# A change to a kernel

A Trainium2 kernel in raw Bass. Each change is traced through the code before it is run; then its result is given, and at the end why.

## The inputs

From the reference program:

~~~python
kernel_name = 'mk_prb_d1_jaxref_r4_3e92ba'
~~~

The reference program's inputs, by name, type and shape:

~~~text
L0_attn_u: float32 [16, 1024, 256]
L0_attn_in_proj_w: float32 [1156, 256]
L0_attn_conv_w: float32 [640, 4]
L0_attn_conv_b: float32 [640]
L0_attn_dt_bias: float32 [4]
L0_attn_A_log: float32 [4]
L0_attn_D: float32 [4]
L0_attn_x_norm_w: float32 [256]
L0_attn_x_norm_b: float32 [256]
L0_attn_rms_w: float32 [512]
L0_attn_out_proj_w: float32 [256, 512]
L0_ffn_w_gate: float32 [704, 256]
L0_ffn_w_up: float32 [704, 256]
L0_ffn_w_down: float32 [256, 704]
~~~

## The kernel

This version passes the check below. Parts that the changes do not touch are left out, as marked.

~~~python
from contextlib import ExitStack
import concourse.bass as bass
from concourse import mybir
F32 = mybir.dt.float32
F32R = mybir.dt.float32r
U32 = mybir.dt.uint32
ALU = mybir.AluOpType
ACT = mybir.ActivationFunctionType
AX = mybir.AxisListType
P = 128
TILES = 4
BLOCK = P * TILES
HALVES = 2
TAPS = 4
FP4 = 16
EPS = 1e-5
ROUND = 1.5 * 2.0 ** 22
EXPONENT = 0x7F800000
JUST_BELOW = 1.0 - 2.0 ** -24
SIXTH = 1.0 / 6.0
# ... lines 21 to 28 left out
    def __init__(self, sem, per, unit=1):
        self.sem, self.per, self.unit = sem, per, unit
        self.credit = per * unit
    def at(self, place, n=None):
        n = self.per - 1 if n is None else n
        return self.sem, place.count(self.per * self.unit, (self.per + n + 1) * self.unit)
# ... lines 35 to 44 left out
        self.before = list(self.per)
# ... lines 46 to 58 left out
        signal, ahead, n = self.read_by[self.order[b][i - 1]]
# ... lines 60 to 63 left out
def build(nc, u, in_proj_w, conv_w, conv_b, dt_bias, A_log, D_skip, x_norm_w, x_norm_b, rms_w,
          out_proj_w, w_gate, w_up, w_down, out):
    SEQS, LEN, DIM = u.shape
    INNER = out_proj_w.shape[1]
    HEADS = A_log.shape[0]
    FF = w_gate.shape[0]
    CONV = conv_w.shape[0]
    STATE = (CONV - INNER) // 2
    KT = DIM // P
    ZT = INNER // P
    XT = CONV // P
    assert LEN == HALVES * BLOCK and INNER == HEADS * P and HEADS == ZT and 2 * STATE == P
    MT = ZT + XT + 1
    DT0 = INNER + CONV
    FT = -(-FF // P)
    FR = FF - (FT - 1) * P
    FH = FF // 2
    WB = DIM // FP4
    HB = FF // FP4
    u_rows = u.rearrange("s (f t p) d -> s f p t d", p=P, t=TILES)
    out_rows = out.rearrange("s (f t p) d -> s f p t d", p=P, t=TILES)
    with ExitStack() as ctx:
        def sb(name, shape, dt=F32):
# ... lines 87 to 93 stand in the diff
        wdown_t = sb("wdown_t", [P, FT, DIM])
        wout_t = sb("wout_t", [P, ZT, DIM])
        ident = sb("ident", [P, P])
        upto = sb("upto", [P, P])
        after = sb("after", [P, P])
        ones = sb("ones", [P, P])
# ... lines 100 to 106 stand in the diff
        a_bc = sb("a_bc", [P, HEADS])
        dtb4 = sb("dtb4", [HEADS, 1])
        diag4 = sb("diag4", [HEADS, HEADS])
        dtb_bc = sb("dtb_bc", [P, HEADS])
        bias = sb("bias", [P, MT])
        bias_tap = sb("bias_tap", [P, XT])
        round_bias = sb("round_bias", [P, 1])
        nsq = sb("nsq", [P, MT + 2])
        u_in = sb("u_in", [P, 2, TILES, DIM])
        stats = sb("stats", [P, TILES, 6])
        mv = sb("mv", [P, TILES, 2])
        ve = sb("ve", [P, TILES])
        rstd1 = sb("rstd1", [P, TILES])
        ve2 = sb("ve2", [P, TILES])
        rstd2 = sb("rstd2", [P, TILES])
        rstd12 = sb("rstd12", [P, TILES])
        u2n = sb("u2n", [P, TILES, DIM])
        xv = sb("xv", [P, TILES * DIM])
        xn = xv[:, :].rearrange("p (t d) -> p t d", t=TILES)
        xe = sb("xe", [P, TILES * DIM])
        xs = sb("xs", [P, TILES * WB])
        xrs = sb("xrs", [P, TILES * WB])
        u2t = [sb("u2t_hi", [P, KT, BLOCK], F32R), sb("u2t_lo", [P, KT, BLOCK], F32R)]
        xqt = [sb("xqt_hi", [P, KT, BLOCK], F32R), sb("xqt_lo", [P, KT, BLOCK], F32R)]
        dtr = sb("dtr", [P, TILES * HEADS])
# ... lines 132 to 146 left out
        before = sb("before", [P, XT, TAPS - 1])
# ... lines 148 to 165 left out
        hs = sb("hs", [P, 2, HB])
        hrs = sb("hrs", [P, 2, HB])
        ht = sb("ht", [P, 2, FT, P])
        att_flat = att[:, :, :, :].rearrange("p a h i -> p (a h i)")
        xdt_flat = xdt[:, :, :, :].rearrange("p a h i -> p (a h i)")
# ... lines 171 to 177 stand in the diff
            jobs.append((name, turns[0]))
            turns.append(turns.pop(0))
        def ffn_jobs(t):
            for j in range(2):
                job("gate", t, j)
# ... lines 183 to 252 left out
        readers, reads = [], [0, 0]
# ... lines 254 to 259 left out
        def signal(name, per, unit=1):
            return Signal(sem(name), per, unit)
# ... lines 262 to 264 left out
        consts_done = sem("consts_done")
        norm_in = sem("norm_in")
        norm_root = sem("norm_root")
# ... lines 268 to 270 left out
        waited = sem("waited")
        moved = [sem("moved_by_dve"), sem("moved_by_act")]
        weight_hi = sem("weight_hi")
        loaded = signal("loaded", 1, 16)
        stored = signal("stored", 1, 16)
        c_moved = signal("c_moved", 1, 16)
        stats_done = signal("stats_done", TILES)
        mv_done = signal("mv_done", 1)
        var2_done = signal("var2_done", 1)
        rstd12_done = signal("rstd12_done", 1)
        xn_done = signal("xn_done", 1)
        xamax_done = signal("xamax_done", 1)
        xs_done = signal("xs_done", 1)
        xrs_done = signal("xrs_done", 1)
        xscale_done = signal("xscale_done", 1)
        xe_done = signal("xe_done", 1)
        xt_done = signal("xt_done", 3)
# ... lines 288 to 293 stand in the diff
        lost_done = signal("lost_done", 1)
        dt_rest_done = signal("dt_rest_done", 1)
        dt_done = signal("dt_done", 1)
        da_done = signal("da_done", 1)
        da_hi_done = signal("da_hi_done", 1)
        da_lo_done = signal("da_lo_done", 1)
        groups = [(0, 1), (2, 3, 4)]
        assert sum(len(group) for group in groups) == XT
        tap_done = signal("tap_done", XT * (TAPS - 1))
        h_done = signal("h_done", TILES * 2)
        hamax_done = signal("hamax_done", TILES)
        hs_done = signal("hs_done", TILES)
        hrs_done = signal("hrs_done", TILES)
# ... lines 307 to 318 left out
        xc_round = signal("xc_round", 1)
# ... lines 320 to 324 left out
        u2n_done = signal("u2n_done", 1)
# ... lines 326 to 336 left out
        rstd1_done = signal("rstd1_done", 1)
        rstd2_done = signal("rstd2_done", 1)
        xv_done = signal("xv_done", 1)
# ... lines 340 to 375 left out
        def tap_of(at, n, j):
            group = groups[n > groups[0][-1]]
            return tap_done.at(at, group[0] * (TAPS - 1) + len(group) * j + n - group[0])
# ... lines 379 to 381 left out
        def _(sp):
            for s in (loaded, stored, c_moved):
                sp.sem_inc(s.sem, s.credit)
            sp.dma_start(u_in[:, 0], u_rows[0, 0]).then_inc(loaded.sem, 16)
            sp.wait_ge(zeros_done, 1)
            sp.dma_start(raw_gate[:, 0:FT - 1], w_gate[0:(FT - 1) * P, :].rearrange("(m p) d -> p m d", p=P)).then_inc(weights_in, 16)
            sp.dma_start(raw_gate[0:FR, FT - 1], w_gate[(FT - 1) * P:FF, :]).then_inc(weights_in, 16)
            sp.dma_start(raw_up[:, 0:FT - 1], w_up[0:(FT - 1) * P, :].rearrange("(m p) d -> p m d", p=P)).then_inc(weights_in, 16)
            sp.dma_start(raw_up[0:FR, FT - 1], w_up[(FT - 1) * P:FF, :]).then_inc(weights_in, 16)
            sp.dma_start(raw_down, w_down.rearrange("(m p) d -> p m d", p=P)).then_inc(weights_in, 16)
            sp.dma_start(raw_in[:, 0:MT - 1], in_proj_w[0:DT0, :].rearrange("(m p) d -> p m d", p=P)).then_inc(weights_in, 16)
            sp.dma_start(raw_in[0:HEADS, MT - 1], in_proj_w[DT0:DT0 + HEADS, :]).then_inc(weights_in, 16)
            sp.dma_start(raw_out, out_proj_w.rearrange("(m p) d -> p m d", p=P)).then_inc(weights_in, 16)
            def body(at, h, more):
                if more:
                    nxt = at.plus(1)
                    sp.wait_ge(*stored.at(at.plus(-1)))
                    sp.sem_inc(waited, 1)
                    src = u_rows[at.seq, 1] if h == 0 else u_rows[at.seq + 1, 0]
                    sp.dma_start(u_in[:, (h + 1) % 2], src).then_inc(loaded.sem, 16)
                sp.wait_ge(*xc_done.at(at, 0))
                sp.sem_inc(waited, 1)
                sp.wait_ge(*ce_done.at(at.plus(-1)))
                sp.sem_inc(waited, 1)
                sp.wait_ge(*bank.filled(at.plus(-1), "score", TILES - 1))
                sp.dma_start(ct[:, :], xc[STATE:P, XT - 1, :]).then_inc(c_moved.sem, 16)
                sp.wait_ge(*out_done.at(at))
                sp.sem_inc(waited, 1)
                sp.dma_start(out_rows[at.seq, h], u_in[:, h]).then_inc(stored.sem, 16)
            blocks(sp, body)
            sp.wait_ge(*stored.at(Place(SEQS - 1, 1)))
        @blk.tensor
        def _(pe):
            for b in range(8):
                pe.sem_inc(bank.filled_sem[b], bank.per[b])
            pe.wait_ge(consts_done, 4)
            pe.wait_ge(raw_ready, 3)
            for n, (srcs, width, rows, dst) in enumerate(moves):
                b, i = bank.setup[n]
                if n >= 8:
                    pe.wait_ge(moved[readers[n - 8][0]], readers[n - 8][1])
                for q, src in enumerate(srcs):
                    mm = nc.tensor.transpose(banks[b][0:rows, q * P:(q + 1) * P], src, ident[:, :])
                mm.then_inc(bank.filled_sem[b], 1)
            b, i = bank.setup[len(moves)]
            pe.wait_ge(raw_ready, 4)
            pe.wait_ge(moved[0], reads[0])
            pe.wait_ge(moved[1], reads[1])
            nc.tensor.matmul(banks[b][:, 0:HEADS], ones[0:HEADS, :], diag4[:, :], start=True, stop=True).then_inc(bank.filled_sem[b], 1)
            pe.wait_ge(moved[0], reads[0] + 1)
            def turn(at, name, source, ready):
                for k in range(KT):
                    pe.wait_ge(*ready.at(at))
                    pe.wait_ge(*bank.emptied(at.plus(-1), "next", name, k))
                    for t in range(TILES):
                        mm = nc.tensor.transpose(banks[bank.of("next", name, k)][:, t * P:(t + 1) * P],
                                                 source[:, t, k * P:(k + 1) * P], ident[:, :])
                    mm.then_inc(bank.filled_sem[bank.of("next", name, k)], 1)
            def thrice(w_hi, w_lo, x):
                return [(k, wt, part_) for k in range(KT) for wt, part_ in ((w_hi, x[0]), (w_lo, x[0]), (w_hi, x[1]))]
            def in_proj(at, b, emptied, col):
                pe.wait_ge(*emptied)
                for n, (k, wt, x) in enumerate(thrice(win_hi, win_lo, u2t)):
                    mm = nc.tensor.matmul(banks[b][:, :], wt[:, k, col:col + P], x[:, k, :],
                                          start=(n == 0), stop=(n == 3 * KT - 1))
                mm.then_inc(bank.filled_sem[b], 1)
            def ffn_up(at, t):
                for j in range(2):
                    for name, c0 in (("gate", j * FH), ("up", FF + j * FH)):
                        b = bank.of(name, t, j)
                        pe.wait_ge(*bank.emptied(at, name, t, j))
                        for n, (k, wt, x) in enumerate(thrice(wgu_hi, wgu_lo, xqt)):
                            mm = nc.tensor.matmul(banks[b][:, 0:FH], x[:, k, t * P:(t + 1) * P],
                                                  wt[:, k, c0:c0 + FH], start=(n == 0), stop=(n == 3 * KT - 1))
                        mm.then_inc(bank.filled_sem[b], 1)
            def x_early(at):
                for m in x_order[:early]:
                    in_proj(at, bank.of("next", "x", m), bank.emptied(at.plus(-1), "next", "x", m), (ZT + m) * P)
            def steps(at):
                b = bank.of("next", "dt")
# ... lines 462 to 471 stand in the diff
            turn(start, "q", xn, xq_done)
            x_early(start)
            def body(at, h, more):
                for m in x_order[early:]:
                    in_proj(at, bank.of("x", m), bank.emptied(at, "x", m), (ZT + m) * P)
# ... lines 477 to 488 left out
                pe.wait_ge(*xqt_done.at(at))
# ... lines 490 to 492 left out
                def scan_in(t):
# ... lines 494 to 497 left out
                    for m in range(ZT):
                        mm = nc.tensor.transpose(banks[b][:, m * P:(m + 1) * P], xc[:, m, cols], ident[:, :])
                    mm.then_inc(bank.filled_sem[b], 1)
# ... lines 501 to 506 left out
                def scan_out(t):
# ... lines 508 to 515 left out
                    for m in range(HEADS):
                        mm = nc.tensor.matmul(banks[b][:, m * P:(m + 1) * P], xdt[:, t % 2, m], att[:, t % 2, m],
                                              start=True, stop=first)
                        if not first:
                            mm = nc.tensor.matmul(banks[b][:, m * P:(m + 1) * P], state[:, t % 2, m], ce[:, t % 2, m],
                                                  start=False, stop=True)
                    mm.then_inc(bank.filled_sem[b], 1)
# ... lines 523 to 525 left out
                    for m in range(HEADS):
                        mm = nc.tensor.matmul(banks[b][0:STATE, m * P:(m + 1) * P], bw[:, t % 2, m], xdt[:, t % 2, m],
                                              start=True, stop=True)
                    mm.then_inc(bank.filled_sem[b], 1)
                def h_turn(t):
                    pe.wait_ge(*hq_done.at(at, t))
                    for part_, ks in ((0, range(0, 4)), (1, range(4, FT))):
                        b = bank.of("ht", t, part_)
                        pe.wait_ge(*bank.emptied(at, "ht", t, part_))
                        for q, k in enumerate(ks):
                            w = P if k < FT - 1 else FR
                            mm = nc.tensor.transpose(banks[b][0:w, q * P:(q + 1) * P],
                                                     hv[:, t % 2, k * P:k * P + w], ident[:, :])
                        mm.then_inc(bank.filled_sem[b], 1)
                def output(t):
# ... lines 541 to 553 left out
                    for m in range(ZT):
                        mm = nc.tensor.matmul(banks[b][:, 0:DIM], g[:, t % 2, m], wout_t[:, m, :],
                                              start=(m == 0), stop=(m == ZT - 1))
                    mm.then_inc(bank.filled_sem[b], 1)
                scan_in(0)
                for t in range(TILES):
# ... lines 560 to 566 left out
                    if t == TILES - 2 and more:
                        turn(at.plus(1), "u", u2n, u2n_done)
                    h_turn(t)
                if more:
                    steps(at.plus(1))
                    turn(at.plus(1), "q", xn, xq_done)
# ... lines 573 to 576 left out
        def _(act):
            for s in (xc_round, u2t_hi_done, xqt_hi_done, dte_done, dtl_done, halo_done, u2n_done, xraw_done, tap3_done, decay_done, carry_done, zs_done,
                      xc_done, xd_done, sg_done, hc_done, ht_done, gsq_done):
                act.sem_inc(s.sem, s.credit)
            for dst, src in ((xw_bc, x_norm_w), (xb_bc, x_norm_b), (rw_bc, rms_w), (d_bc[:, :], D_skip), (a_bc[:, :], A_log)):
                act.dma_start(dst, src.unsqueeze(0).broadcast_to((P, src.shape[0]))).then_inc(params_in, 16)
            act.dma_start(cw[:, :, :], conv_w.rearrange("(m p) j -> p m j", p=P)).then_inc(params_in, 16)
# ... lines 584 to 589 stand in the diff
                if len(dst) == 2 or readers[n][0] == 1:
                    act.wait_ge(*bank.setup_filled(n))
                    act.activation(dst[0], banks[bank.setup[n][0]][0:rows, 0:width],
                                   ACT.Copy).then_inc(weight_hi if len(dst) == 2 else moved[1], 1)
            def turned(at, name, dst, done, guard):
                for k in range(KT):
                    b = bank.of("next", name, k)
                    act.wait_ge(*bank.filled(at.plus(-1), "next", name, k))
# ... lines 598 to 618 stand in the diff
                act.wait_ge(*one_plus_done.at(at))
                act.activation(dtl[:, :], dtw[:, :], ACT.Ln).then_inc(dtl_done.sem, 1)
            def halo(at, h):
                act.wait_ge(*xraw_done.at(at.plus(-1)))
                act.wait_ge(*tap_done.at(at.plus(-1)))
                act.activation(xraw[:, :, 0:TAPS - 1], xraw[:, :, BLOCK:] if h else before[:, :, :],
                               ACT.Copy).then_inc(halo_done.sem, 1)
                act.wait_ge(*halo_done.at(at))
                act.sem_inc(waited, 1)
                act.wait_ge(*bank.filled(at.plus(-1), "score", TILES - 1))
                act.sem_inc(waited, 1)
                act.wait_ge(*c_moved.at(at.plus(-1)))
                act.sem_inc(waited, 1)
                act.wait_ge(*xd_done.at(at.plus(-1)))
                act.sem_inc(waited, 1)
            def convolved(at, ns):
                for n in ns:
                    m = x_order[n]
                    if n < early:
                        b = bank.of("next", "x", m)
                        act.wait_ge(*bank.filled(at.plus(-1), "next", "x", m))
                    else:
                        b = bank.of("x", m)
                        act.wait_ge(*bank.filled(at, "x", m))
                    act.activation(xraw[:, m, TAPS - 1:], banks[b][:, :], ACT.Identity,
# ... lines 644 to 652 stand in the diff
            halo(start, 0)
            convolved(start, range(early))
            def h_round(at, t):
                act.wait_ge(*he_done.at(at, t))
                act.activation(he[:, :], he[:, :], ACT.Relu, bias=round_bias[:, 0:1], scale=ROUND).then_inc(hc_done.sem, 1)
            def body(at, h, more):
# ... lines 659 to 671 left out
                for n, m in enumerate(x_order):
# ... lines 673 to 675 left out
                for m in range(ZT):
# ... lines 677 to 680 left out
                    act.activation(zs[:, m, :], banks[b][:, :], ACT.Silu, bias=bias[:, m:m + 1]).then_inc(zs_done.sem, 1)
                for m in range(ZT):
# ... lines 683 to 685 left out
                    act.activation(xd[:, m, :], xc[:, m, :], ACT.Copy, scale=d_bc[:, m:m + 1]).then_inc(xd_done.sem, 1)
# ... lines 687 to 694 left out
                for t in range(TILES):
                    if t < TILES - 1:
                        gates(at, t + 1)
                    if t == 0 and more:
                        act.wait_ge(*bank.filled(at.plus(-1), "next", "u", KT - 1))
# ... lines 700 to 706 left out
                    if t == TILES - 2 and more:
                        turned(at.plus(1), "u", u2t[0], u2t_hi_done, bank.filled(at, "z", ZT - 1))
                    for part_, k0, k1, rows in ((0, 0, 4, P), (1, 4, FT - 1, P), (1, FT - 1, FT, FR)):
# ... lines 710 to 715 left out
                        c0 = (k0 - 4 * part_) * P
                        ins = act.activation(ht[0:rows, t % 2, k0:k1].rearrange("p k i -> p (k i)"),
                                             banks[b][0:rows, c0:c0 + (k1 - k0) * P], ACT.Copy)
                        if k1 != FT - 1:
                            ins.then_inc(ht_done.sem, 1)
# ... lines 721 to 728 left out
        def _(pool):
            for s in (rstd1_done, rstd2_done, xv_done, xq_done, da_upto_done, att_done, ce_done,
                      kept_done, hq_done, hv_done, rg_done, g_done, gpair_done, gsum_done):
                pool.sem_inc(s.sem, s.credit)
            pool.memset(raw_in[:, MT - 1], 0.0)
# ... lines 734 to 740 stand in the diff
            pool.memset(round_bias[:, :], -ROUND)
            pool.memset(ones[:, :], 1.0).then_inc(consts_done, 1)
            pool.wait_ge(consts_done, 1)
            pool.affine_select(out=ident[:, :], in_=ident[:, :], compare_op=ALU.not_equal, fill=1.0, base=0,
                               pattern=[[-1, P]], channel_multiplier=1).then_inc(consts_done, 1)
            pool.affine_select(out=upto[:, :], in_=upto[:, :], compare_op=ALU.is_ge, fill=0.0, base=0,
# ... lines 747 to 754 stand in the diff
            def second_root(at):
                pool.wait_ge(*var2_done.at(at))
                pool.tensor_tensor(rstd2[:, :], ve2[:, :], minus_half[:, 0:TILES], ALU.pow).then_inc(rstd2_done.sem, 1)
            def spread(x, n):
                return x.unsqueeze(2).broadcast_to((P, n, FP4))
            def x_over_scale(at):
                pool.wait_ge(*xscale_done.at(at))
                pool.wait_ge(*u2n_done.at(at))
                pool.tensor_tensor(xv[:, :].rearrange("p (b e) -> p b e", e=FP4),
                                   xn.rearrange("p t (b e) -> p (t b) e", e=FP4),
                                   spread(xrs[:, :], TILES * WB), ALU.mult).then_inc(xv_done.sem, 1)
            def x_times_scale(at):
                pool.wait_ge(*xround_done.at(at))
                v = xv[:, :].rearrange("p (b e) -> p b e", e=FP4)
                pool.tensor_tensor(v, v, spread(xs[:, :], TILES * WB), ALU.mult).then_inc(xq_done.sem, 1)
            root(start)
            second_root(start)
            pool.wait_ge(*xscale_done.at(start))
            pool.wait_ge(*u2n_done.at(start))
            pool.tensor_tensor(xv[:, :].rearrange("p (b e) -> p b e", e=FP4),
                               xn.rearrange("p t (b e) -> p (t b) e", e=FP4),
                               spread(xrs[:, :], TILES * WB), ALU.mult).then_inc(xv_done.sem, 1)
            x_times_scale(start)
            def log_decays(at, tiles=range(TILES)):
                for t in tiles:
                    if t == 0:
                        pool.wait_ge(*da_lo_done.at(at))
                        pool.wait_ge(*bank.filled(at.plus(-1), "cum", TILES - 1))
                    for dst, src in zip(da_upto, (da_hi, da_lo)):
# ... lines 784 to 789 stand in the diff
                v = hv[:, t % 2].rearrange("p (b e) -> p b e", e=FP4)
                pool.tensor_tensor(v, v, spread(hrs[:, t % 2], HB), ALU.mult).then_inc(hv_done.sem, 1)
            def h_times_scale(at, t):
                pool.wait_ge(*hround_done.at(at, t))
                v = hv[:, t % 2].rearrange("p (b e) -> p b e", e=FP4)
                pool.tensor_tensor(v, v, spread(hs[:, t % 2], HB), ALU.mult).then_inc(hq_done.sem, 1)
            def rms_root(at, t):
                pool.wait_ge(*rq_done.at(at, t))
                pool.tensor_tensor(rg[:, t % 2:t % 2 + 1], rq[:, t % 2:t % 2 + 1], minus_half[:, 0:1],
                                   ALU.pow).then_inc(rg_done.sem, 1)
            def body(at, h, more):
# ... lines 801 to 809 left out
                def add_squares(t):
                    pool.wait_ge(*gsq_done.at(at, t))
                    pool.tensor_tensor(gsq[:, t % 2, 0:2], gsq[:, t % 2, 0:2], gsq[:, t % 2, 2:4], ALU.add).then_inc(gpair_done.sem, 1)
                    pool.wait_ge(*gpair_done.at(at, t))
                    pool.tensor_tensor(gsq[:, t % 2, 0], gsq[:, t % 2, 0], gsq[:, t % 2, 1], ALU.add).then_inc(gsum_done.sem, 1)
                for t in range(TILES):
# ... lines 816 to 832 left out
                    if h or t:
                        pool.wait_ge(*state_done.at(*((at, t - 1) if t else (at.plus(-1), TILES - 1))))
                        pool.tensor_tensor(kept[:, :, :], state[:, t % 2],
                                           carry[:, t, :, P - 1:P].broadcast_to((STATE, HEADS, P)),
                                           ALU.mult).then_inc(kept_done.sem, 1)
                    else:
                        pool.sem_inc(kept_done.sem, 1)
# ... lines 840 to 852 left out
                    log_decays(at.plus(1), (0, 1))
                rms_root(at, TILES - 1)
                if more:
                    log_decays(at.plus(1), (2, 3))
            blocks(pool, body)
# ... lines 858 to 864 stand in the diff
            chain = [0]
            def link(ins):
# ... lines 867 to 872 stand in the diff
            link(dve.tensor_reduce(nsq[:, 0:MT], scratch[:, 0:MT * DIM].rearrange("p (m d) -> p m d", m=MT), AX.X, ALU.add))
            link(dve.tensor_tensor(scratch[:, 0:2 * INNER], raw_out_flat, raw_out_flat, ALU.mult))
            dve.tensor_reduce(nsq[:, MT:MT + 2], scratch[:, 0:2 * INNER].rearrange("p (m d) -> p m d", m=2), AX.X,
                              ALU.add).then_inc(norm_in, 1)
            for raw in raw_q:
                width = raw.shape[1]
                nb = width // FP4
                q3 = raw.rearrange("p (b e) -> p b e", e=FP4)
                grain = scratch[:, 0:width]
                link(dve.tensor_reduce(wamax[:, 0:nb], q3, AX.X, ALU.max, apply_absolute_value=True))
                link(dve.tensor_scalar(wamax[:, 0:nb], wamax[:, 0:nb], SIXTH, 1e-12, ALU.mult, ALU.max))
                link(dve.reciprocal(wrs[:, 0:nb], wamax[:, 0:nb]))
                link(dve.tensor_scalar(wrs[:, 0:nb], wrs[:, 0:nb], JUST_BELOW, None, ALU.mult))
                link(dve.tensor_tensor(q3, q3, wrs[:, 0:nb].unsqueeze(2).broadcast_to((P, nb, FP4)), ALU.mult))
                link(dve.tensor_scalar(grain.bitcast(U32), raw.bitcast(U32), EXPONENT, None, ALU.bitwise_and))
                link(dve.tensor_scalar(grain, grain, 1.0, ROUND, ALU.max, ALU.mult))
                link(dve.tensor_tensor(raw, raw, grain, ALU.add))
                link(dve.tensor_tensor(raw, raw, grain, ALU.subtract))
                link(dve.tensor_tensor(q3, q3, wamax[:, 0:nb].unsqueeze(2).broadcast_to((P, nb, FP4)), ALU.mult))
            dve.sem_inc(raw_ready, 1)
            dve.wait_ge(norm_root, 1)
            dve.wait_ge(params_in, 8 * 16)
            link(dve.tensor_scalar(nsq[:, :], nsq[:, :], 1e-6, None, ALU.max))
            link(dve.reciprocal(nsq[:, :], nsq[:, :]))
            link(dve.tensor_scalar(nsq[:, 0:MT], nsq[:, 0:MT], float(DIM) ** -0.5, None, ALU.mult))
# ... lines 898 to 901 left out
            link(dve.tensor_tensor(raw_in, raw_in, xw_bc[:, :].unsqueeze(1).broadcast_to((P, MT, DIM)), ALU.mult))
            dve.sem_inc(raw_ready, 1)
            link(dve.tensor_tensor(raw_out, raw_out, nsq[:, MT:MT + 2].unsqueeze(2).broadcast_to((P, 2, INNER)), ALU.mult))
            link(dve.tensor_tensor(raw_out, raw_out, rw_bc[:, :].unsqueeze(1).broadcast_to((P, 2, INNER)), ALU.mult))
            dve.sem_inc(raw_ready, 1)
            link(dve.memset(before[:, :, :], 0.0))
            tap3 = cw[:, :, TAPS - 1]
            link(dve.tensor_tensor(bias_tap[:, :], bias[:, ZT:ZT + XT], tap3, ALU.mult))
            link(dve.tensor_tensor(bias_tap[:, :], bias_tap[:, :], cb[:, :], ALU.add))
            link(dve.tensor_tensor(dtb4[:, :], dtb4[:, :], bias[0:HEADS, MT - 1:MT], ALU.add))
            dve.wait_ge(consts_done, 4)
# ... lines 913 to 915 left out
            dve.sem_inc(raw_ready, 1)
# ... lines 917 to 919 left out
            for n, (srcs, width, rows, dst) in enumerate(moves):
                if readers[n][0] == 0:
                    dve.wait_ge(*bank.setup_filled(n))
                    psum = banks[bank.setup[n][0]][0:rows, 0:width]
                    if len(dst) == 2:
                        split += 1
                        dve.wait_ge(weight_hi, split)
# ... lines 927 to 984 stand in the diff
                        dve.wait_ge(*guard)
                    dve.wait_ge(*hi_done.at(at, k))
                    dve.tensor_tensor(dst[1][:, k], banks[bank.of("next", name, k)][:, :], dst[0][:, k].bitcast(F32),
                                      ALU.subtract).then_inc(done.sem, 1)
# ... lines 989 to 997 stand in the diff
            def steps_out(at):
                dve.wait_ge(*dte_done.at(at))
                dve.tensor_scalar(dtw[:, :], dte[:, :], 1.0, None, ALU.add).then_inc(one_plus_done.sem, 1)
                dve.wait_ge(*one_plus_done.at(at))
                dve.scalar_tensor_tensor(out=dtn[:, :], in0=dtw[:, :], scalar=-1.0, in1=dte[:, :], op0=ALU.add,
                                         op1=ALU.subtract).then_inc(lost_done.sem, 1)
                dve.wait_ge(*lost_done.at(at))
                dve.scalar_tensor_tensor(out=dtr[:, :], in0=dtr[:, :], scalar=0.0, in1=dtn[:, :], op0=ALU.max,
                                         op1=ALU.subtract).then_inc(dt_rest_done.sem, 1)
                dve.wait_ge(*dt_rest_done.at(at))
                dve.wait_ge(*dtl_done.at(at))
                dve.tensor_tensor(dts[:, :, :].rearrange("p t h -> p (t h)"), dtr[:, :], dtl[:, :],
                                  ALU.add).then_inc(dt_done.sem, 1)
                dve.wait_ge(*dt_done.at(at))
                dve.wait_ge(*da_upto_done.at(at.plus(-1)))
                dve.tensor_tensor(da[:, :, :], dts[:, :, :], a_bc[:, :].unsqueeze(1).broadcast_to((P, TILES, HEADS)),
                                  ALU.mult).then_inc(da_done.sem, 1)
                dve.wait_ge(*da_done.at(at))
                dve.tensor_copy(da_hi[:, :, :], da[:, :, :]).then_inc(da_hi_done.sem, 1)
                dve.wait_ge(*da_hi_done.at(at))
                dve.tensor_tensor(da_lo[:, :, :], da[:, :, :], da_hi[:, :, :].bitcast(F32),
                                  ALU.subtract).then_inc(da_lo_done.sem, 1)
            rest(start, "u", u2t, u2t_hi_done, u2t_done, None)
# ... lines 1021 to 1023 left out
            def other_taps(at, group):
                for j in range(TAPS - 1):
                    for n in group:
# ... lines 1027 to 1034 left out
                        dve.scalar_tensor_tensor(out=xc[:, m, :], in0=xraw[:, m, j:j + BLOCK], scalar=cw[:, m, j:j + 1],
                                                 in1=xc[:, m, :], op0=ALU.mult, op1=ALU.add).then_inc(tap_done.sem, 1)
            other_taps(start, groups[0])
            def h_make(at, t):
                for j in range(2):
# ... lines 1040 to 1047 left out
                    dve.tensor_tensor(hv[:, t % 2, j * FH:(j + 1) * FH], sg[:, j * FH:(j + 1) * FH], banks[b][:, 0:FH],
                                      ALU.mult).then_inc(h_done.sem, 1)
                dve.wait_ge(*h_done.at(at, 2 * t + 1))
                dve.tensor_reduce(hs[:, t % 2], hv[:, t % 2].rearrange("p (b e) -> p b e", e=FP4), AX.X, ALU.max,
                                  apply_absolute_value=True).then_inc(hamax_done.sem, 1)
                dve.wait_ge(*hamax_done.at(at, t))
                dve.tensor_scalar(hs[:, t % 2], hs[:, t % 2], SIXTH, 1e-12, ALU.mult, ALU.max).then_inc(hs_done.sem, 1)
                dve.wait_ge(*hs_done.at(at, t))
                dve.reciprocal(hrs[:, t % 2], hs[:, t % 2]).then_inc(hrs_done.sem, 1)
                dve.wait_ge(*hrs_done.at(at, t))
                dve.tensor_scalar(hrs[:, t % 2], hrs[:, t % 2], JUST_BELOW, None, ALU.mult).then_inc(hscale_done.sem, 1)
            def h_exponent(at, t):
                dve.wait_ge(*hv_done.at(at, t))
                dve.tensor_scalar(he[:, :].bitcast(U32), hv[:, t % 2].bitcast(U32), EXPONENT, None,
                                  ALU.bitwise_and).then_inc(he_done.sem, 1)
            def h_to_grid(at, t):
                dve.wait_ge(*hc_done.at(at, t))
                dve.scalar_tensor_tensor(out=hv[:, t % 2], in0=he[:, :], scalar=ROUND, in1=hv[:, t % 2], op0=ALU.add,
                                         op1=ALU.add).then_inc(htm_done.sem, 1)
                dve.wait_ge(*htm_done.at(at, t))
                dve.scalar_tensor_tensor(out=hv[:, t % 2], in0=he[:, :], scalar=ROUND, in1=hv[:, t % 2], op0=ALU.add,
                                         op1=ALU.subtract, reverse1=True).then_inc(hround_done.sem, 1)
            def body(at, h, more):
# ... lines 1071 to 1074 left out
                def scan_operands(t):
# ... lines 1076 to 1081 left out
                    dve.tensor_tensor(xdt[:, t % 2], banks[b][:, :].rearrange("p (h i) -> p h i", h=HEADS),
                                      dts[:, t].unsqueeze(2).broadcast_to((P, HEADS, P)), ALU.mult).then_inc(xdt_done.sem, 1)
# ... lines 1084 to 1087 left out
                    dve.tensor_tensor(bw[:, t % 2], banks[b2][:, 0:STATE].unsqueeze(1).broadcast_to((P, HEADS, STATE)),
                                      decay[:, t, :, P - 1:P].broadcast_to((P, HEADS, STATE)), ALU.mult).then_inc(bw_done.sem, 1)
# ... lines 1090 to 1098 left out
                for t in range(TILES):
# ... lines 1100 to 1122 left out
                    psum = banks[b][0:STATE, :].rearrange("p (h i) -> p h i", h=HEADS)
# ... lines 1124 to 1179 left out
~~~

## The check

Each version is built for the chip and then run in the instruction-level simulator with its race detector on. The run must end, and the outputs must be finite and agree with the reference within bounds. A version can fail by a data race, a semaphore race, a deadlock, NaN or inf, wrong values, a read of memory that it has not written, or a refusal by the build. The simulator fills memory that was never written with NaN and refuses most reads of bytes that still belong to an earlier tile.

## Change 1, to the kernel above

~~~diff
--- before.py
+++ after.py
@@ -87,7 +87,7 @@
             return ctx.enter_context(nc.sbuf_tensor(name, shape, dt))
         def sem(name):
             return ctx.enter_context(nc.semaphore(name))
-        win_hi = sb("win_hi", [P, KT, DT0 + HEADS], F32R)
+        win_hi = sb("win_hi", [P, KT, DT0 + 2 * HEADS], F32R)
         win_lo = sb("win_lo", [P, KT, DT0 + HEADS], F32R)
         wgu_hi = sb("wgu_hi", [P, KT, 2 * FF], F32R)
         wgu_lo = sb("wgu_lo", [P, KT, 2 * FF], F32R)
@@ -100,7 +100,6 @@
         after_r = sb("after_r", [P, P], F32R)
         ones_r = sb("ones_r", [P, P], F32R)
         minus_half = sb("minus_half", [P, 2 * TILES])
-        half = sb("half", [P, MT + 2])
         cw = sb("cw", [P, XT, TAPS])
         cb = sb("cb", [P, XT])
         d_bc = sb("d_bc", [P, HEADS])
@@ -171,7 +170,8 @@
         xw_bc, xb_bc, rw_bc = att_flat[:, 0:DIM], att_flat[:, DIM:2 * DIM], att_flat[:, 2 * DIM:2 * DIM + INNER]
         WBLOCKS = (2 * FT * DIM + 2 * FF) // FP4
         wamax, wrs = xdt_flat[:, 0:WBLOCKS], xdt_flat[:, WBLOCKS:2 * WBLOCKS]
-        assert 2 * DIM + INNER <= 2 * HEADS * P and 2 * WBLOCKS <= 2 * HEADS * P
+        half = xdt_flat[:, 2 * WBLOCKS:2 * WBLOCKS + MT + 2]
+        assert 2 * DIM + INNER <= 2 * HEADS * P and 2 * WBLOCKS + MT + 2 <= 2 * HEADS * P
         banks = [ctx.enter_context(nc.psum_tensor(f"bank{b}", [P, 512], F32)) for b in range(8)]
         jobs, turns = [], [0, 1, 2, 3, 4, 5, 6, 7]
         def job(*name):
@@ -288,6 +288,7 @@
         xround_done = signal("xround_done", 1)
         u2t_done = signal("u2t_done", KT)
         xqt_done = signal("xqt_done", KT)
+        dt_part_done = signal("dt_part_done", 1)
         dtr_done = signal("dtr_done", 1)
         minus_abs_done = signal("minus_abs_done", 1)
         one_plus_done = signal("one_plus_done", 1)
@@ -462,10 +463,12 @@
                 pe.wait_ge(*u2t_done.at(at))
                 pe.wait_ge(*bank.emptied(at.plus(-1), "next", "dt"))
                 for t in range(TILES):
-                    for n, (k, wt, x) in enumerate(thrice(win_hi, win_lo, u2t)):
-                        mm = nc.tensor.matmul(banks[b][:, t * HEADS:(t + 1) * HEADS],
-                                              x[:, k, t * P:(t + 1) * P], wt[:, k, DT0:DT0 + HEADS],
-                                              start=(n == 0), stop=(n == 3 * KT - 1))
+                    c0 = 2 * t * HEADS
+                    for k in range(KT):
+                        nc.tensor.matmul(banks[b][:, c0:c0 + 2 * HEADS], u2t[0][:, k, t * P:(t + 1) * P],
+                                         win_hi[:, k, DT0:DT0 + 2 * HEADS], start=(k == 0), stop=False)
+                        mm = nc.tensor.matmul(banks[b][:, c0:c0 + HEADS], u2t[1][:, k, t * P:(t + 1) * P],
+                                              win_hi[:, k, DT0:DT0 + HEADS], start=False, stop=(k == KT - 1))
                 mm.then_inc(bank.filled_sem[b], 1)
             turn(start, "u", u2n, u2n_done)
             steps(start)
@@ -584,6 +587,18 @@
             act.dma_start(cb[:, :], conv_b.rearrange("(m p) -> p m", p=P),
                           allow_slow_non_contiguous=True).then_inc(params_in, 16)
             act.dma_start(dtb4[:, :], dt_bias.unsqueeze(1)).then_inc(params_in, 16)
+            def norm_again(at):
+                act.wait_ge(*rstd2_done.at(at))
+                act.wait_ge(*xn_done.at(at))
+                for t in range(TILES):
+                    ins = act.activation(u2n[:, t], xn[:, t], ACT.Copy, scale=rstd2[:, t:t + 1])
+                ins.then_inc(u2n_done.sem, 1)
+            def x_round(at):
+                act.wait_ge(*xe_done.at(at))
+                act.activation(xe[:, :], xe[:, :], ACT.Relu, bias=round_bias[:, 0:1], scale=ROUND).then_inc(xc_round.sem, 1)
+            act.wait_ge(consts_done, 4)
+            norm_again(start)
+            x_round(start)
             act.wait_ge(params_in, 8 * 16)
             act.activation(a_bc[:, :], a_bc[:, :], ACT.Exp).then_inc(a_exp, 1)
             for n, (srcs, width, rows, dst) in enumerate(moves):
@@ -598,21 +613,12 @@
                     if guard is not None:
                         act.wait_ge(*guard)
                     act.activation(dst[:, k, :], banks[b][:, :], ACT.Copy).then_inc(done.sem, 1)
-            def x_round(at):
-                act.wait_ge(*xe_done.at(at))
-                act.activation(xe[:, :], xe[:, :], ACT.Relu, bias=round_bias[:, 0:1], scale=ROUND).then_inc(xc_round.sem, 1)
             def gates(at, t):
                 for j in range(2):
                     b = bank.of("gate", t, j)
                     act.wait_ge(*bank.filled(at, "gate", t, j))
                     act.wait_ge(*(h_done.at(at, 2 * t - 2 + j) if t else h_done.at(at.plus(-1), 2 * TILES - 2 + j)))
                     act.activation(sg[:, j * FH:(j + 1) * FH], banks[b][:, 0:FH], ACT.Silu).then_inc(sg_done.sem, 1)
-            def norm_again(at):
-                act.wait_ge(*rstd2_done.at(at))
-                act.wait_ge(*xn_done.at(at))
-                for t in range(TILES):
-                    ins = act.activation(u2n[:, t], xn[:, t], ACT.Copy, scale=rstd2[:, t:t + 1])
-                ins.then_inc(u2n_done.sem, 1)
             def softplus(at):
                 act.wait_ge(*minus_abs_done.at(at))
                 act.activation(dte[:, :], dtn[:, :], ACT.Exp).then_inc(dte_done.sem, 1)
@@ -644,9 +650,6 @@
                                    bias=bias[:, ZT + m:ZT + m + 1]).then_inc(xraw_done.sem, 1)
                     act.activation(xc[:, m, :], banks[b][:, :], ACT.Identity, bias=bias_tap[:, m:m + 1],
                                    scale=cw[:, m, TAPS - 1:TAPS]).then_inc(tap3_done.sem, 1)
-            act.wait_ge(consts_done, 4)
-            norm_again(start)
-            x_round(start)
             turned(start, "u", u2t[0], u2t_hi_done, None)
             softplus(start)
             turned(start, "q", xqt[0], xqt_hi_done, None)
@@ -734,7 +737,7 @@
             pool.memset(raw_gate[:, FT - 1], 0.0)
             pool.memset(raw_up[:, FT - 1], 0.0).then_inc(zeros_done, 1)
             pool.memset(minus_half[:, :], -0.5)
-            pool.memset(half[:, :], 0.5)
+            pool.memset(half, 0.5)
             pool.memset(ident[:, :], 0.0)
             pool.memset(upto[:, :], 1.0)
             pool.memset(after[:, :], 1.0)
@@ -747,8 +750,6 @@
                                pattern=[[1, P]], channel_multiplier=-1).then_inc(consts_done, 1)
             pool.affine_select(out=after[:, :], in_=after[:, :], compare_op=ALU.is_ge, fill=0.0, base=-1,
                                pattern=[[-1, P]], channel_multiplier=1).then_inc(consts_done, 1)
-            pool.wait_ge(norm_in, 1)
-            pool.tensor_tensor(nsq[:, :], nsq[:, :], half[:, :], ALU.pow).then_inc(norm_root, 1)
             def root(at):
                 pool.wait_ge(*mv_done.at(at))
                 pool.tensor_tensor(rstd1[:, :], ve[:, :], minus_half[:, 0:TILES], ALU.pow).then_inc(rstd1_done.sem, 1)
@@ -784,6 +785,8 @@
                         ins = pool.tensor_tensor(dst[:, t], upto[:, :].unsqueeze(1).broadcast_to((P, HEADS, P)),
                                                  src[:, t].bitcast(F32).unsqueeze(2).broadcast_to((P, HEADS, P)), ALU.mult)
                     ins.then_inc(da_upto_done.sem, 1)
+            pool.wait_ge(norm_in, 1)
+            pool.tensor_tensor(nsq[:, :], nsq[:, :], half, ALU.pow).then_inc(norm_root, 1)
             log_decays(start)
             def h_over_scale(at, t):
                 pool.wait_ge(*hscale_done.at(at, t))
@@ -858,7 +861,7 @@
         @blk.vector
         def _(dve):
             for s in (stats_done, mv_done, var2_done, rstd12_done, xn_done, xamax_done, xs_done, xrs_done,
-                      xscale_done, xe_done, xt_done, xround_done, dtr_done, minus_abs_done, one_plus_done, lost_done, dt_rest_done, dt_done, da_done, da_hi_done, da_lo_done, tap_done, u2t_done, xqt_done, h_done, hamax_done, hs_done, hrs_done,
+                      xscale_done, xe_done, xt_done, xround_done, dt_part_done, dtr_done, minus_abs_done, one_plus_done, lost_done, dt_rest_done, dt_done, da_done, da_hi_done, da_lo_done, tap_done, u2t_done, xqt_done, h_done, hamax_done, hs_done, hrs_done,
                       hscale_done, he_done, htm_done, hround_done, xdt_done, scm_done, bw_done, rq_done, mix_done,
                       out_done, yd_done, state_done):
                 dve.sem_inc(s.sem, s.credit)
@@ -867,6 +870,55 @@
                 chain[0] += 1
                 ins.then_inc(setup_dve, 1)
                 dve.wait_ge(setup_dve, chain[0])
+            def norm_stats(at, h):
+                dve.wait_ge(*loaded.at(at))
+                for t in range(TILES):
+                    dve.bn_stats(stats[:, t], u_in[:, h, t]).then_inc(stats_done.sem, 1)
+                dve.wait_ge(*stats_done.at(at))
+                dve.sem_inc(waited, 1)
+                for t in range(TILES):
+                    mm = dve.bn_aggr(mv[:, t], stats[:, t])
+                mm.then_inc(rstd12_done.sem, 1)
+                dve.wait_ge(*rstd12_done.at(at, 0))
+                dve.tensor_scalar(ve[:, :], mv[:, :, 1], EPS, None, ALU.add).then_inc(mv_done.sem, 1)
+            def norm_second(at):
+                dve.wait_ge(*rstd1_done.at(at))
+                dve.tensor_tensor(ve2[:, :], mv[:, :, 1], rstd1[:, :], ALU.mult).then_inc(xt_done.sem, 1)
+                dve.wait_ge(*xt_done.at(at, 0))
+                dve.tensor_tensor(ve2[:, :], ve2[:, :], rstd1[:, :], ALU.mult).then_inc(xt_done.sem, 1)
+                dve.wait_ge(*xt_done.at(at, 1))
+                dve.tensor_scalar(ve2[:, :], ve2[:, :], EPS, None, ALU.add).then_inc(var2_done.sem, 1)
+            def norm_apply(at, h):
+                for t in range(TILES):
+                    ins = dve.tensor_scalar(xn[:, t], u_in[:, h, t], mv[:, t, 0:1], rstd1[:, t:t + 1], ALU.subtract, ALU.mult)
+                ins.then_inc(xn_done.sem, 1)
+            def x_scales(at):
+                dve.wait_ge(*xn_done.at(at))
+                dve.tensor_reduce(xs[:, :], xn.rearrange("p t (b e) -> p (t b) e", e=FP4), AX.X, ALU.max,
+                                  apply_absolute_value=True).then_inc(xamax_done.sem, 1)
+                dve.wait_ge(*xamax_done.at(at))
+                dve.tensor_scalar(xs[:, :], xs[:, :], SIXTH, 1e-12, ALU.mult, ALU.max).then_inc(xs_done.sem, 1)
+                dve.wait_ge(*xs_done.at(at))
+                dve.reciprocal(xrs[:, :], xs[:, :]).then_inc(xrs_done.sem, 1)
+                dve.wait_ge(*xrs_done.at(at))
+                dve.tensor_scalar(xrs[:, :], xrs[:, :], JUST_BELOW, None, ALU.mult).then_inc(xscale_done.sem, 1)
+            def x_exponent(at):
+                dve.wait_ge(*xv_done.at(at))
+                dve.tensor_scalar(xe[:, :].bitcast(U32), xv[:, :].bitcast(U32), EXPONENT, None,
+                                  ALU.bitwise_and).then_inc(xe_done.sem, 1)
+            def x_to_grid(at):
+                dve.wait_ge(*xc_round.at(at))
+                dve.scalar_tensor_tensor(out=xv[:, :], in0=xe[:, :], scalar=ROUND, in1=xv[:, :], op0=ALU.add,
+                                         op1=ALU.add).then_inc(xt_done.sem, 1)
+                dve.wait_ge(*xt_done.at(at, 2))
+                dve.scalar_tensor_tensor(out=xv[:, :], in0=xe[:, :], scalar=ROUND, in1=xv[:, :], op0=ALU.add,
+                                         op1=ALU.subtract, reverse1=True).then_inc(xround_done.sem, 1)
+            norm_stats(start, 0)
+            norm_second(start)
+            norm_apply(start, 0)
+            x_scales(start)
+            x_exponent(start)
+            x_to_grid(start)
             dve.wait_ge(weights_in, 8 * 16)
             link(dve.memset(nsq[:, 0:1], 0.0))
             link(dve.tensor_tensor(scratch[:, 0:MT * DIM], arena[:, a_in:a_out], arena[:, a_in:a_out], ALU.mult))
@@ -927,58 +979,12 @@
                         dve.tensor_tensor(dst[1], psum, dst[0].bitcast(F32), ALU.subtract).then_inc(moved[0], 1)
                     else:
                         dve.tensor_copy(dst[0], psum).then_inc(moved[0], 1)
+            for n in range(KT):
+                dve.wait_ge(moved[0], reads[0])
+                dve.tensor_copy(win_hi[:, n, DT0 + HEADS:DT0 + 2 * HEADS], win_lo[:, n, DT0:DT0 + HEADS])
             dve.wait_ge(*bank.setup_filled(len(moves)))
             b = bank.setup[len(moves)][0]
             dve.tensor_copy(dtb_bc[:, :], banks[b][:, 0:HEADS]).then_inc(moved[0], 1)
-            def norm_stats(at, h):
-                dve.wait_ge(*loaded.at(at))
-                for t in range(TILES):
-                    dve.bn_stats(stats[:, t], u_in[:, h, t]).then_inc(stats_done.sem, 1)
-                dve.wait_ge(*stats_done.at(at))
-                dve.sem_inc(waited, 1)
-                for t in range(TILES):
-                    mm = dve.bn_aggr(mv[:, t], stats[:, t])
-                mm.then_inc(rstd12_done.sem, 1)
-                dve.wait_ge(*rstd12_done.at(at, 0))
-                dve.tensor_scalar(ve[:, :], mv[:, :, 1], EPS, None, ALU.add).then_inc(mv_done.sem, 1)
-            def norm_second(at):
-                dve.wait_ge(*rstd1_done.at(at))
-                dve.tensor_tensor(ve2[:, :], mv[:, :, 1], rstd1[:, :], ALU.mult).then_inc(xt_done.sem, 1)
-                dve.wait_ge(*xt_done.at(at, 0))
-                dve.tensor_tensor(ve2[:, :], ve2[:, :], rstd1[:, :], ALU.mult).then_inc(xt_done.sem, 1)
-                dve.wait_ge(*xt_done.at(at, 1))
-                dve.tensor_scalar(ve2[:, :], ve2[:, :], EPS, None, ALU.add).then_inc(var2_done.sem, 1)
-            def norm_apply(at, h):
-                for t in range(TILES):
-                    ins = dve.tensor_scalar(xn[:, t], u_in[:, h, t], mv[:, t, 0:1], rstd1[:, t:t + 1], ALU.subtract, ALU.mult)
-                ins.then_inc(xn_done.sem, 1)
-            def x_scales(at):
-                dve.wait_ge(*xn_done.at(at))
-                dve.tensor_reduce(xs[:, :], xn.rearrange("p t (b e) -> p (t b) e", e=FP4), AX.X, ALU.max,
-                                  apply_absolute_value=True).then_inc(xamax_done.sem, 1)
-                dve.wait_ge(*xamax_done.at(at))
-                dve.tensor_scalar(xs[:, :], xs[:, :], SIXTH, 1e-12, ALU.mult, ALU.max).then_inc(xs_done.sem, 1)
-                dve.wait_ge(*xs_done.at(at))
-                dve.reciprocal(xrs[:, :], xs[:, :]).then_inc(xrs_done.sem, 1)
-                dve.wait_ge(*xrs_done.at(at))
-                dve.tensor_scalar(xrs[:, :], xrs[:, :], JUST_BELOW, None, ALU.mult).then_inc(xscale_done.sem, 1)
-            def x_exponent(at):
-                dve.wait_ge(*xv_done.at(at))
-                dve.tensor_scalar(xe[:, :].bitcast(U32), xv[:, :].bitcast(U32), EXPONENT, None,
-                                  ALU.bitwise_and).then_inc(xe_done.sem, 1)
-            def x_to_grid(at):
-                dve.wait_ge(*xc_round.at(at))
-                dve.scalar_tensor_tensor(out=xv[:, :], in0=xe[:, :], scalar=ROUND, in1=xv[:, :], op0=ALU.add,
-                                         op1=ALU.add).then_inc(xt_done.sem, 1)
-                dve.wait_ge(*xt_done.at(at, 2))
-                dve.scalar_tensor_tensor(out=xv[:, :], in0=xe[:, :], scalar=ROUND, in1=xv[:, :], op0=ALU.add,
-                                         op1=ALU.subtract, reverse1=True).then_inc(xround_done.sem, 1)
-            norm_stats(start, 0)
-            norm_second(start)
-            norm_apply(start, 0)
-            x_scales(start)
-            x_exponent(start)
-            x_to_grid(start)
             def rest(at, name, dst, hi_done, done, guard):
                 for k in range(KT):
                     if guard is not None:
@@ -989,9 +995,12 @@
             def steps_in(at):
                 b = bank.of("next", "dt")
                 dve.wait_ge(*bank.filled(at.plus(-1), "next", "dt"))
-                dve.tensor_tensor(dtr[:, :].rearrange("p (t h) -> p t h", t=TILES),
-                                  banks[b][:, 0:TILES * HEADS].rearrange("p (t h) -> p t h", t=TILES),
-                                  dtb_bc[:, :].unsqueeze(1).broadcast_to((P, TILES, HEADS)), ALU.add).then_inc(dtr_done.sem, 1)
+                psum = banks[b][:, 0:2 * TILES * HEADS].rearrange("p (t h) -> p t h", t=TILES)
+                dtr3 = dtr[:, :].rearrange("p (t h) -> p t h", t=TILES)
+                dve.tensor_tensor(dtr3, psum[:, :, 0:HEADS], dtb_bc[:, :].unsqueeze(1).broadcast_to((P, TILES, HEADS)),
+                                  ALU.add).then_inc(dt_part_done.sem, 1)
+                dve.wait_ge(*dt_part_done.at(at))
+                dve.tensor_tensor(dtr3, dtr3, psum[:, :, HEADS:2 * HEADS], ALU.add).then_inc(dtr_done.sem, 1)
                 dve.wait_ge(*dtr_done.at(at))
                 dve.scalar_tensor_tensor(out=dtn[:, :], in0=dtr[:, :], scalar=-1.0, in1=dtr[:, :], op0=ALU.mult,
                                          op1=ALU.min).then_inc(minus_abs_done.sem, 1)
~~~

### Trace

1. The hunks, in order.
- `win_hi` grows from `DT0 + HEADS` to `DT0 + 2 * HEADS` columns.
- The buffer `half` goes; it becomes `xdt_flat[:, 2 * WBLOCKS:2 * WBLOCKS + MT + 2]`, with a larger assert.
- New signal `dt_part_done`, one increment per block.
- PE `steps`: per tile, two matmuls per `k` into 8 columns of the "dt" bank instead of three into 4.
- ACT: `norm_again` and `x_round` are defined, and called for `start`, before the wait on `params_in`.
- Pool: `memset(half, 0.5)`; the square root of `nsq` moves from before `root(start)` to just before `log_decays(start)`.
- DVE: `dt_part_done` joins the credit list; the normalisation functions and their `start` calls move ahead of the wait on `weights_in`.
- DVE: KT copies from `win_lo` into the new `win_hi` columns, before the `dtb_bc` copy.
- DVE `steps_in`: two adds, ordered by `dt_part_done`.

2. Space. `win_hi` gains KT * HEADS * 4 bytes per partition, while `half` gives back (MT + 2) * 4. `MT = ZT + XT + 1` with ZT = HEADS = 4 (the groups give XT = 5, and 5P = 4P + 2 * STATE) is 10. The gain is 16 * KT, which is 32 bytes if KT is 2, and the release is 48 bytes. The growth is negligible.

3. Does `half` meet another user of `xdt_flat`? `wamax` takes `0:WBLOCKS`, `wrs` takes `WBLOCKS:2 * WBLOCKS`, and `half` begins at `2 * WBLOCKS`. The build-time assert keeps its end inside `2 * HEADS * P` = 1024 columns. Every access in the quantising loop is `[:, 0:nb]`, inside its own piece. The large setup scratch spans at least `MT * DIM` columns, more than xdt's 1024 for any DIM of 128 or more, so it is not this tensor; its definition is left out.

4. Can the scan overwrite `half` before Pool reads it? The read carries `.then_inc(norm_root, 1)`. DVE does `dve.wait_ge(norm_root, 1)` in setup, and the first `xdt` write is in `scan_operands`, later on DVE. The overwrite is ordered. The memset comes before `pool.memset(ones...).then_inc(consts_done, 1)` and Pool then waits for that. Each Q7 core also reads only its own partitions of `half`. Closed by `pool.wait_ge(consts_done, 1)`.

5. Can the moved startup deadlock? The chain by hand:
- SP issues `u_in[:, 0]` as its first DMA. DVE `norm_stats` waits `loaded` and ends with `mv_done`.
- Pool, with no wait on `norm_in` in front now, runs `root(start)` and gives `rstd1_done`.
- DVE `norm_second` gives `var2_done`; Pool `second_root` gives `rstd2_done`; DVE `norm_apply` gives `xn_done`.
- ACT has `consts_done` 4 from Pool's setup, then runs `norm_again` on `rstd2_done` and `xn_done`, giving `u2n_done`.
- DVE `x_scales` gives `xscale_done`; Pool writes `xv` and gives `xv_done`; DVE gives `xe_done`; ACT `x_round` gives `xc_round`; DVE `x_to_grid` gives `xround_done`; Pool gives `xq_done`.
- DVE goes on to the weights and gives `norm_in`; Pool, past `x_times_scale`, takes the root and gives `norm_root`, which DVE needs next.
Had the Pool root stayed in front of `root(start)`, DVE would have stalled in `norm_second` before ever giving `norm_in`. The move of both together closes the cycle question. ACT's `a_exp` and `weight_hi` come after its early part, and nothing in the early part needs them.

6. Do the early calls share bytes with raw weights? `u2n`, `xv`, `xe`, `xs`, `xrs`, `stats`, `mv`, `ve`, `ve2`, `rstd1`, `rstd2` and `u_in` all have their own `sb(...)` lines. `scratch` reaches `MT * DIM` = 10 * DIM columns, whereas `xv`, `xe` and `u2n` have 4 * DIM and `u_in` 8 * DIM. It cannot be one of these. The arena's definition is left out, but these printed names are allocated separately. `round_bias` and `minus_half` are written by Pool before the `consts_done` increments, and ACT waits for 4.

7. Are names used before they exist? DVE's `rest`, `steps_in` and `steps_out` remain where they were, after the moved block. `norm_again` and `x_round` stand before their calls on ACT, in the same function as the later bodies. On Pool, `half` is a plain AP, used without a further slice, and its 12 columns match `nsq`.

8. The new `win_hi` columns. For n = 0 and the last n = KT - 1, DVE waits `moved[0]` to reach `reads[0]`, the count that PE also uses for all DVE moves. The split store `dve.tensor_tensor(dst[1], psum, ...)` carries `moved[0]`, so `win_lo` has landed. The copies carry no increment of their own. Does PE see them? The next DVE instruction after them is the `dtb_bc` copy with `.then_inc(moved[0], 1)`, and PE waits `moved[0] >= reads[0] + 1` before any `steps`. The Trainium skill's PSUM page calls the VectorE queue strict FIFO. A further gate is `pe.wait_ge(*u2t_done.at(at))`, incremented by DVE `rest`, several semaphore-gated DVE instructions later. Source and destination are both F32R, already rounded. The exact slices of `moves` are left out; a printed trace of an open-ended `win_hi` slice does not exist.

9. The PE arithmetic, HEADS = 4. For t = 0, `c0` = 0: k = 0 writes columns 0..7 with `start`, from u_hi against [W_hi | W_lo]; then columns 0..3 gain u_lo * W_hi; k = KT - 1 adds to both. For t = 2, `c0` = 16; for t = 3, `c0` = 24 and the end is 32, inside 512. The sum of the two halves is hi*hi + lo*hi + hi*lo, the same three terms as `thrice`.

10. Does a later `start` spoil a finished tile? As the PSUM page of the Trainium skill states, the first matmul of a group clears written-bits over the whole bank but leaves data. Tile t is complete before tile t + 1 starts, so nothing accumulates into it again. At k = 1 of one tile its eight bits are still set from k = 0, so the product adds rather than overwrites.

11. Columns `c0 + 4 .. c0 + 7` never get a matmul with `stop=True`. Is the read of them refused? The same page says the last-matmul flag has no effect on hardware, and that a synchronised read of a partial sum is allowed. How the simulator treats an unclosed group is not stated; the bits themselves are set and the data final. This stays a small residue.

12. `steps_in`. The view covers `2 * TILES * HEADS` = 32 columns as [P, 4, 8]; slices 0:4 and 4:8 match `dtr3`. Each add has one PSUM input, which VectorE permits. The in-place second add waits `dt_part_done.at(at)`, and that signal is credited by DVE and incremented once per call. The last PSUM read now carries `dtr_done`, so a release hung on `dtr_done` covers both reads; the `read_by` table is left out. The readers of `dtr` still wait `dtr_done`. PE's single fill increment sits on the final matmul, and matmuls complete in program order.

13. Weighing. No certain fault was found. The riskiest new access is PE's read of the copied `win_hi` columns, closed by `pe.wait_ge(moved[0], reads[0] + 1)` behind the DVE copies. Next are the columns of step 11 that get no `stop=True` of their own, then `half` under `xdt`, closed by `norm_root`. The forecast is a pass.

Verdict before the run: it passes the check (chance of passing: 83 in 100).

### Result

The version failed with a semaphore race.

~~~text
SemaphoreRace: SP (I-82) increments semaphore 121:loaded from 32 to 48 and is not ordered after DVE (I-3694)'s wait for it >= 32, which can be met by SP (I-55) (incremented it to 32) and also by this update: on hardware the wait may pass after either.
~~~

## Trying a fix

The message sets SP's increment of `loaded` from 32 to 48 against DVE's wait for at least 32. SP's credit gives 16 and its first load, I-55, gives 32. I-82 is the load of the second block in `body`: before it SP waits only for `stored.at(at.plus(-1))`, which is 16 at the start and met by SP's own credit. It therefore follows neither the completion of I-55 nor DVE's wait. The change moved `norm_stats(start, 0)` ahead of `dve.wait_ge(weights_in, 8 * 16)`, so nothing stands before that wait; the old place behind the weights likely covered the gap. Step 5 followed the chain for deadlock only. A repair can order each further load after the increment already counted. A wait by SP on `loaded.at(at)` does so in every block and keeps the early normalisation.

~~~diff
--- before.py
+++ after.py
@@ -400,4 +400,5 @@
                     sp.sem_inc(waited, 1)
                     src = u_rows[at.seq, 1] if h == 0 else u_rows[at.seq + 1, 0]
+                    sp.wait_ge(*loaded.at(at))
                     sp.dma_start(u_in[:, (h + 1) % 2], src).then_inc(loaded.sem, 16)
                 sp.wait_ge(*xc_done.at(at, 0))
~~~

SP now passes 32 before it issues the load that gives 48, so that increment follows the one DVE counted, and the same holds in each later block. The load waited for was issued earlier by SP and needs nothing that comes after it, so no cycle arises. Counts and space stay as they were. The remaining risk is a fault that the first one hid, such as the columns of step 11 that get no `stop=True` of their own or the left-out slices of `moves`. Chance of passing: 80 in 100.

The patched version passed the check.

The run confirms that the added wait closes the race; the patched version was not run on a chip. It cures the fault: SP issues no second load before the first has landed, and so gives up the overlap of those two loads. The wait stands under `if more:`, as the load does, so the last block has neither. Between I-55 and I-82 SP also waits for `zeros_done`, which orders nothing on `loaded`. It may be needed only in the first. That the weights wait had covered the gap is inferred from the pass of the kernel before the change.

## Why change 1 failed

The rule, from the message and the settled semantics: a load's increment that a wait did not count must follow that wait or the increments it counted, unless the waiter already knew that those had landed. Before the change, likely, all eight full counts of `weights_in` showed that the earlier load had landed, since the DMA page says each engine's increment lands after its earlier writes. DVE's wait on `loaded` then had nothing left to decide. A chip could meet early completions of the later load and stale partitions; the eight transfers between probably make this rare, but they do not rule it out.

The trace in hindsight. Step 5 stopped short. It wrote "DVE `norm_stats` waits `loaded` and ends with `mv_done`" and asked only whether the chain could deadlock. It took for granted that the count could mean nothing but the first load.

Listing the increments of `loaded` would have shown `sp.dma_start(u_in[:, (h + 1) % 2], src).then_inc(loaded.sem, 16)`. Step 1 noted the move past the wait on `weights_in`, and step 6 looked at the early calls only for shared bytes and for constants written in time; no step asked what that wait had ordered. Step 13 then found no certain fault.

Step 8 leans on FIFO order for copies without an increment. The patched version keeps those copies and the columns of step 11 that get no `stop=True` of their own, so the check accepts both. Neither acceptance proves anything about a chip.

To carry over. When a change moves a wait on a semaphore ahead of another wait, list every increment that can reach its value, and check that each one the wait does not count is ordered after the wait or after the counted increments, not merely let through by an initial credit.
